# A change to a kernel

A Trainium2 kernel in Tile. Each change is traced through the code before it is run; then its result is given, and at the end why.

## The inputs

The reference program's inputs, by name, type and shape:

~~~text
x: float32 [128, 128, 256]
adj: int32 [128, 128, 128]
L0_gnn_weight: float32 [3, 256, 256]
L0_gnn_w_ih: float32 [768, 256]
L0_gnn_w_hh: float32 [768, 256]
L0_gnn_b_ih: float32 [768]
L0_gnn_b_hh: float32 [768]
L1_gnn_W: float32 [256, 256]
L1_gnn_a: float32 [1, 512]
~~~

## The kernel

This version passes the check below.

~~~python
from contextlib import ExitStack
import concourse.bass as bass
import concourse.tile as tile
from concourse import mybir
from concourse.masks import make_identity
from concourse._compat import with_exitstack
F32 = mybir.dt.float32
I32 = mybir.dt.int32
AF = mybir.ActivationFunctionType
ALU = mybir.AluOpType
AX = mybir.AxisListType
P = 128
D = 256
C = D // P
G = 4
T = G * P
H = T // 2
NL = 3
EPS = 1e-5
ALPHA = 0.2
BIG = 1e30
@with_exitstack
def preln_gnn_kernel(
    ctx: ExitStack,
    tc: tile.TileContext,
    x: bass.AP,
    adj: bass.AP,
    weight_t: bass.AP,
    w_ih_t: bass.AP,
    w_hh_t: bass.AP,
    b_ih: bass.AP,
    b_hh: bass.AP,
    gat_w: bass.AP,
    gat_w_t: bass.AP,
    gat_a: bass.AP,
    out: bass.AP,
):
    nc = tc.nc
    B = x.shape[0]
    NG = B // G
    const = ctx.enter_context(tc.tile_pool(name="const", bufs=1))
    io = ctx.enter_context(tc.tile_pool(name="io", bufs=6))
    ps_sum = ctx.enter_context(tc.tile_pool(name="ps_sum", bufs=1, space=bass.MemoryType.PSUM))
    ps_misc = ctx.enter_context(tc.tile_pool(name="ps_misc", bufs=3, space=bass.MemoryType.PSUM))
    def on_pe(instruction):
        tc.keep_in_program_order(instruction)
    put = on_pe
    def misc_bank(name):
        return ps_misc.tile([P, T], F32, tag="misc", name=name)
    gate_bank = misc_bank
    def load(g):
        xt = io.tile([P, G, D], F32, tag="xt", name=f"xt_{g}")
        nc.sync.dma_start(xt, x[g * G : (g + 1) * G].rearrange("b t d -> t b d"))
        at = io.tile([P, G, P], I32, tag="at", name=f"at_{g}", bufs=2)
        nc.sync.dma_start(at, adj[g * G : (g + 1) * G].rearrange("b s t -> s b t"))
        return xt, at
    loaded = {0: load(0)}
    setup = ExitStack()
    once = setup.enter_context(tc.tile_pool(name="once", bufs=1))
    ident = const.tile([P, P], F32, name="ident")
    make_identity(nc, ident)
    mhalf = const.tile([P, G], F32, name="mhalf")
    nc.gpsimd.memset(mhalf, -0.5)
    wih = once.tile([P, C, 3 * D], F32, name="wih")
    nc.sync.dma_start(wih, w_ih_t.rearrange("(c p) o -> p c o", p=P))
    wt = once.tile([P, NL, C, D], F32, name="wt")
    nc.sync.dma_start(
        wt.rearrange("p l c d -> p (l c) d"),
        weight_t.rearrange("l (c p) d -> p (l c) d", p=P),
    )
    whh = once.tile([P, C, 3 * D], F32, name="whh")
    nc.sync.dma_start(whh, w_hh_t.rearrange("(c p) o -> p c o", p=P))
    bih = const.tile([P, 3 * C], F32, name="bih")
    nc.sync.dma_start(bih, b_ih)
    bhh = const.tile([P, 3 * C], F32, name="bhh")
    nc.sync.dma_start(bhh, b_hh)
    gw = once.tile([P, C, D], F32, name="gw")
    nc.sync.dma_start(gw, gat_w.rearrange("(c p) f -> p c f", p=P))
    gwt = const.tile([P, C, D], F32, name="gwt")
    nc.sync.dma_start(gwt, gat_w_t.rearrange("(c p) o -> p c o", p=P))
    ga = const.tile([P, 2 * C], F32, name="ga")
    nc.sync.dma_start(ga, gat_a)
    brz = const.tile([P, 2 * C], F32, name="brz")
    nc.vector.tensor_add(brz, bih[:, 0 : 2 * C], bhh[:, 0 : 2 * C])
    nc.vector.tensor_scalar_mul(brz, brz, 0.5)
    bhn = const.tile([P, C], F32, name="bhn")
    nc.vector.tensor_scalar_mul(bhn, bhh[:, 2 * C : 3 * C], 0.5)
    wf = once.tile([P, NL, C, 3 * D], F32, name="wf")
    for l in range(NL):
        for c in range(C):
            for n in range(2):
                cols = slice(n * 3 * P, (n + 1) * 3 * P)
                pw = gate_bank(f"pw_{l}_{c}_{n}")
                for k in range(C):
                    on_pe(
                        nc.tensor.matmul(
                            pw[:, 0 : 3 * P],
                            wt[:, l, k, c * P : (c + 1) * P],
                            wih[:, k, cols],
                            start=(k == 0),
                            stop=(k == C - 1),
                        )
                    )
                nc.vector.tensor_copy(wf[:, l, c, cols], pw[:, 0 : 3 * P])
    S1, S2, S3, S4, N22, W11, W12 = range(7)
    def stationary_sums(w, name):
        s = const.tile([P, 3, 7, P], F32, name=f"s_{name}")
        v = w.rearrange("p k (g o m) -> p k g o m", g=3, o=2)
        eng = nc.gpsimd
        w11, w21 = v[:, 0, :, 0, :], v[:, 0, :, 1, :]
        w12, w22 = v[:, 1, :, 0, :], v[:, 1, :, 1, :]
        eng.tensor_tensor(s[:, :, S1, :], w21, w22, ALU.add)
        eng.tensor_tensor(s[:, :, S2, :], s[:, :, S1, :], w11, ALU.subtract)
        eng.tensor_tensor(s[:, :, S3, :], w11, w21, ALU.subtract)
        eng.tensor_tensor(s[:, :, S4, :], w12, s[:, :, S2, :], ALU.subtract)
        eng.tensor_scalar(s[:, :, N22, :], w22, -1.0, None, ALU.mult)
        nc.scalar.copy(s[:, :, W11, :], w11)
        nc.scalar.copy(s[:, :, W12, :], w12)
        return s
    s_hh = stationary_sums(whh, "hh")
    s_f = [stationary_sums(wf[:, l], f"f{l}") for l in range(NL)]
    zero = once.tile([P, T], F32, name="zero")
    nc.vector.memset(zero, 0.0)
    c1 = ps_sum.tile([P, 2, T], F32, name="c1")
    c2 = ps_sum.tile([P, 2, H], F32, name="c2")
    u = ps_sum.tile([P, 2, H], F32, name="u")
    m7 = ps_sum.tile([P, 2, H], F32, name="m7")
    for bank in (c1[:, 0, :], c1[:, 1, :], c2.rearrange("p g t -> p (g t)")):
        on_pe(nc.tensor.matmul(bank, ident, zero, start=True, stop=True))
    ab = once.tile([P, 2, C, P], F32, name="ab")
    nc.gpsimd.memset(ab, 1.0)
    wa = const.tile([P, 2, D], F32, name="wa")
    for i in range(2):
        pa = gate_bank(f"pa_{i}")
        for k in range(C):
            col = i * C + k
            nc.vector.tensor_scalar_mul(ab[:, i, k, :], ab[:, i, k, :], ga[:, col : col + 1])
            on_pe(
                nc.tensor.matmul(
                    pa[:, 0:D], ab[:, i, k, :], gw[:, k, :], start=(k == 0), stop=(k == C - 1)
                )
            )
        nc.vector.tensor_copy(wa[:, i, :], pa[:, 0:D])
    setup.close()
    work = ctx.enter_context(tc.tile_pool(name="work", bufs=2))
    gate = ctx.enter_context(tc.tile_pool(name="gate", bufs=2))
    small = ctx.enter_context(tc.tile_pool(name="small", bufs=4))
    PE, ACT, DVE, DVE2, POOL = "PE", "ACT", "DVE", "DVE2", "POOL"
    HOP = 0.15
    class Order:
        def __init__(self):
            self.free = dict.fromkeys((PE, ACT, DVE, POOL, "port"), 0.0)
            self.tasks = []
        def begin(self, engine, ready):
            start = max(self.free[DVE if engine == DVE2 else engine], ready + HOP)
            if engine in (DVE2, POOL):
                start = max(start, self.free["port"])
            return start
        def take(self, engine, length, ready):
            done = self.begin(engine, ready) + length
            self.free[DVE if engine == DVE2 else engine] = done
            if engine in (DVE2, POOL):
                self.free["port"] = done
            return done
        def add(self, rank, generator):
            task = [rank, generator, next(generator, None)]
            if task[2] is not None:
                self.tasks.append(task)
                self.tasks.sort(key=lambda t: t[0])
            return task
        def issue(self, task):
            done = self.take(*task[2])
            try:
                task[2] = task[1].send(done)
            except StopIteration:
                task[2] = None
                self.tasks.remove(task)
            return done
        def fill(self, until, close=()):
            while True:
                best = None
                for task in self.tasks:
                    engine, length, ready = task[2]
                    if engine == PE:
                        continue
                    start = self.begin(engine, ready)
                    late = start + length > until + 0.1 if engine[:3] in close else start >= until
                    if not late and (best is None or start < best[0] - 0.05):
                        best = start, task
                if best is None:
                    return
                self.issue(best[1])
        def matmuls(self, most):
            end = self.free[PE] + most
            while True:
                for task in self.tasks:
                    engine, length, ready = task[2]
                    if engine == PE and ready + HOP <= self.free[PE] + 0.05 and self.free[PE] < end:
                        self.issue(task)
                        break
                else:
                    return
        def finish(self, tasks):
            tasks = [t for t in tasks if t[2] is not None]
            while tasks:
                best = None
                for task in self.tasks:
                    engine, _, ready = task[2]
                    start = self.begin(engine, ready)
                    if engine == PE and start > self.free[PE] + 0.1 and task not in tasks:
                        continue
                    if best is None or start < best[0] - 0.05:
                        best = start, task
                self.issue(best[1])
                tasks = [t for t in tasks if t[2] is not None]
    order = Order()
    def norm_scales(src, ready, name):
        st = small.tile([P, G, 6], F32, tag="st", name=f"st_{name}")
        mv = small.tile([P, G, 2], F32, tag="mv", name=f"mv_{name}")
        for k in range(G):
            t = yield DVE, 0.31, ready
            put(nc.vector.bn_stats(st[:, k, :], src[:, k, :]))
            t = yield DVE, 0.1, t - HOP
            put(nc.vector.bn_aggr(mv[:, k, :], st[:, k, :]))
        t = yield DVE, 0.08, t - HOP
        ve = small.tile([P, G], F32, tag="ve", name=f"ve_{name}")
        put(nc.vector.tensor_scalar_add(ve, mv[:, :, 1], EPS))
        t = yield POOL, 1.05, t
        rstd = small.tile([P, G], F32, tag="rstd", name=f"rstd_{name}")
        put(nc.gpsimd.tensor_tensor(rstd, ve, mhalf, ALU.pow))
        t = yield POOL, 0.2, t - HOP
        nm = small.tile([P, G], F32, tag="nmean", name=f"nmean_{name}")
        put(nc.gpsimd.tensor_scalar(nm, mv[:, :, 0], -1.0, None, ALU.mult))
        t = yield POOL, 0.2, t - HOP
        nb = small.tile([P, G], F32, tag="nb", name=f"nb_{name}")
        put(nc.gpsimd.tensor_tensor(nb, nm, rstd, ALU.mult))
        return rstd, nb, t
    def norm_apply(src, rstd, nb, ready, name):
        h = None
        for k in range(G):
            t = yield ACT, 0.5, ready
            if h is None:
                h = work.tile([P, G, D], F32, tag="h", name=f"h_{name}", bufs=5)
            put(nc.scalar.activation(
                h[:, k, :], src[:, k, :], AF.Relu, bias=nb[:, k : k + 1], scale=rstd[:, k : k + 1]
            ))
        return h, t
    def columns_tile(tag, name):
        return work.tile(
            [P, C, T], F32, tag=tag, name=f"{tag}_{name}", bufs=6 if tag == "hT" else 2
        )
    T1, D1, T2, T4, T3 = range(5)
    def moving_sums(X, ready, name):
        yield DVE2, 0.36, ready
        t = work.tile([P, 5, H], F32, tag=f"t{name[0]}", name=f"t_{name}")
        put(nc.vector.tensor_tensor(t[:, T3, :], X[:, 1, H:T], X[:, 0, H:T], ALU.subtract))
        yield DVE2, 0.62, ready
        put(nc.vector.tensor_tensor(t[:, T1 : D1 + 1, :], X[:, :, H:T], X[:, :, 0:H], ALU.subtract))
        yield DVE2, 0.36, ready
        put(nc.vector.tensor_tensor(t[:, T2, :], X[:, 1, H:T], t[:, T1, :], ALU.subtract))
        done = yield DVE2, 0.36, ready
        put(nc.vector.tensor_tensor(t[:, T4, :], t[:, D1, :], t[:, T1, :], ALU.subtract))
        return t, done
    def to_columns(h, ready, name):
        banks = []
        for c in range(C):
            t = yield PE, 0.44, ready
            pt = misc_bank(f"pt_{name}_{c}")
            for k in range(G):
                put(nc.tensor.transpose(
                    pt[:, k * P : (k + 1) * P], h[:, k, c * P : (c + 1) * P], ident
                ))
            banks.append((pt, t))
        hT = None
        for c, (pt, t) in enumerate(banks):
            t = yield ACT, 0.57, t
            if hT is None:
                hT = columns_tile("hT", name)
            put(nc.scalar.copy(hT[:, c, :], pt))
        return hT, t
    def to_rows(hT, ready, name):
        banks = []
        for half in range(G // 2):
            t = yield PE, 0.44, ready
            pt = misc_bank(f"pr_{name}_{half}").rearrange("p (k d) -> p k d", d=D)
            for k in range(2):
                for c in range(C):
                    n = half * 2 + k
                    put(nc.tensor.transpose(
                        pt[:, k, c * P : (c + 1) * P], hT[:, c, n * P : (n + 1) * P], ident
                    ))
            banks.append((pt, t))
        return banks
    def rows(s, ready, name):
        banks = yield from to_rows(s.hT, ready, name)
        h = None
        for half, (pt, t) in enumerate(banks):
            t = yield ACT, 0.57, t
            if h is None:
                h = work.tile([P, G, D], F32, tag="h", name=f"h_{name}", bufs=5)
            put(nc.scalar.copy(h[:, half * 2 : half * 2 + 2, :], pt))
        return h, t
    def hidden_sums(s, ready, name):
        s.tH, s.tH_ready = yield from moving_sums(s.hT, ready, f"h_{name}")
    def gathered(h, A, ready, name):
        banks = []
        for c in range(C):
            t = yield PE, 0.9, ready
            pa = misc_bank(f"{name}_{c}")
            for k in range(G):
                put(nc.tensor.matmul(
                    pa[:, k * P : (k + 1) * P],
                    h[:, k, c * P : (c + 1) * P],
                    A[:, k, :],
                    start=True,
                    stop=True,
                ))
            banks.append((pa, t))
        return banks
    def inputs(s, ready):
        name = f"{s.g}_{s.l}"
        s.hidden = order.add(1, hidden_sums(s, ready, name))
        if s.l:
            s.h, ready = yield from rows(s, ready, name)
        banks = yield from gathered(s.h, s.A, ready, f"pa_{name}")
        aT = None
        for c, (pa, t) in enumerate(banks):
            t = yield ACT, 0.57, t
            if aT is None:
                aT = columns_tile("aT", name)
            put(nc.scalar.copy(aT[:, c, :], pa))
        s.aT = aT
        s.tA, s.operands_ready = yield from moving_sums(aT, t, f"a_{name}")
    def candidate(s, r, hn, v, ready):
        for o in (1, 0):
            s.v_ready[o] = yield DVE2, 0.62, ready[o]
            put(nc.vector.scalar_tensor_tensor(
                v[:, o, :], r[:, o, :], 1.0, hn[:, o, :], ALU.add, ALU.mult
            ))
    def state(s, o, old, new, v, z, d, ready):
        n = v[:, o, :]
        t = yield ACT, 0.66, ready
        put(nc.scalar.activation(n, n, AF.Tanh, bias=bih[:, 2 * C + o : 2 * C + o + 1], scale=1.0))
        t = yield DVE2, 0.62, t
        put(nc.vector.tensor_tensor(d[:, o, :], old[:, o, :], n, ALU.subtract))
        t = yield DVE2, 0.62, t - HOP
        put(nc.vector.scalar_tensor_tensor(
            d[:, o, :], z[:, o, :], 1.0, d[:, o, :], ALU.add, ALU.mult
        ))
        t = yield DVE2, 0.62, t - HOP
        put(nc.vector.scalar_tensor_tensor(new[:, o, :], d[:, o, :], 0.5, n, ALU.mult, ALU.add))
        s.halves.append(t)
        if len(s.halves) == C:
            s.hT = new
            s.l += 1
            if s.l < NL:
                s.task = order.add(1, inputs(s, max(s.halves)))
            else:
                order.add(2, epilogue(s, max(s.halves)))
    def gru_step(s, last):
        name = f"{s.g}_{s.l}"
        l, hT, aT, tH, tA = s.l, s.hT, s.aT, s.tH, s.tA
        def half(X, c, n):
            return X[:, c, n * H : (n + 1) * H]
        hid, given = (s_hh, hT, tH), (s_f[l], aT, tA)
        def product(gates, to, weight, raw, sums, ready=0.0, first=False, close=()):
            for q, (gate_no, ends) in enumerate(gates):
                for i, (S, X, t) in enumerate(ends):
                    put(nc.tensor.matmul(
                        to(q), S[:, gate_no, weight, :], half(X, *raw) if raw else t[:, sums, :],
                        start=first and q == 0 and i == 0, stop=(i == len(ends) - 1),
                        skip_group_check=True,
                    ))
            admit()
            done = order.take(PE, 1.3, ready)
            order.fill(done, close)
            order.matmuls(1.0)
            return done
        def blocks(no, gates):
            m = gate.tile([P, 2, H], F32, tag="m", name=f"m_{name}_{no}")
            c22 = gate.tile([P, 2, H], F32, tag="c22", name=f"c22_{name}_{no}")
            done = product(gates, lambda q: u[:, q, :], W11, (0, 0), None, banks["u"], True, (ACT,))
            t = order.take(ACT, 0.57, max(done, banks["c1"]))
            put(nc.scalar.copy(c1[:, :, 0:H], u))
            done = product(gates, lambda q: m7[:, q, :], S3, None, T3, 0.0, True, (ACT,))
            tm = order.take(ACT, 0.57, done)
            put(nc.scalar.copy(m, m7))
            done = product(gates, lambda q: u[:, q, :], S2, None, T2, t, False, (DVE,))
            t = order.take(DVE, 0.62, max(done, tm, banks["c2"]))
            put(nc.vector.tensor_tensor(c2, u, m, ALU.add))
            product(gates, lambda q: c1[:, q, 0:H], W12, (1, 0), None)
            done = product(gates, lambda q: u[:, q, :], S1, None, T1, t, False, (ACT,))
            t = order.take(ACT, 0.57, done)
            put(nc.scalar.copy(c1[:, :, H:T], u))
            order.fill(t, (DVE,))
            tc22 = banks["u"] = order.take(DVE, 0.62, t)
            put(nc.vector.tensor_tensor(c22, u, m, ALU.add))
            done = product(gates, lambda q: c2[:, q, :], N22, None, T4, 0.0, False, (ACT, DVE))
            yield c22, tc22, done
            done = product(
                gates, lambda q: c1[:, q, H:T], S4, (1, 1), None, t, False, (ACT, DVE)
            )
            yield c22, tc22, done
        phase = blocks(0, [(0, (hid, given)), (2, (hid,))])
        c22, t22, done = next(phase)
        r = gate.tile([P, C, T], F32, tag="r", name=f"r_{name}", bufs=1)
        hn = gate.tile([P, C, T], F32, tag="hn", name=f"hn_{name}", bufs=1)
        v = gate.tile([P, C, T], F32, tag="v", name=f"v_{name}")
        def reset(o, cols, src, length, ready):
            t = order.take(ACT, length, ready)
            put(nc.scalar.activation(
                r[:, o, cols], src, AF.Tanh, bias=brz[:, o : o + 1], scale=0.5
            ))
            return t
        def state_half(o, cols, src, length, ready):
            t = order.take(ACT, length, ready)
            put(nc.scalar.activation(
                hn[:, o, cols], src, AF.Identity, bias=bhn[:, o : o + 1], scale=0.5
            ))
            return t
        low, high, full = slice(0, H), slice(H, T), slice(0, T)
        reset(1, high, c22[:, 0, :], 0.38, t22)
        reset(1, low, c2[:, 0, :], 0.38, done)
        banks["c2"] = state_half(1, low, c2[:, 1, :], 0.38, done)
        _, _, done = next(phase)
        reset(0, full, c1[:, 0, :], 0.6, done)
        banks["c1"] = state_half(0, full, c1[:, 1, :], 0.6, done)
        t1 = state_half(1, high, c22[:, 1, :], 0.38, t22)
        s.v_ready = [0.0, 0.0]
        half_task = order.add(0, candidate(s, r, hn, v, (banks["c1"], t1)))
        phase = blocks(1, [(1, (hid, given)), (2, (given,))])
        c22, t22, done = next(phase)
        order.finish([half_task])
        order.finish(last)
        z = gate.tile([P, C, T], F32, tag="z", name=f"z_{name}", bufs=1)
        d = gate.tile([P, C, T], F32, tag="d", name=f"d_{name}", bufs=1)
        def update(o, cols, src, length, ready):
            t = order.take(ACT, length, ready)
            put(nc.scalar.activation(
                z[:, o, cols], src, AF.Tanh, bias=brz[:, C + o : C + o + 1], scale=0.5
            ))
            return t
        def add_half(o, cols, src, length, ready):
            t = order.take(DVE, length, max(ready, s.v_ready[o]))
            put(nc.vector.tensor_tensor(v[:, o, cols], v[:, o, cols], src, ALU.add))
            return t
        add_half(1, high, c22[:, 1, :], 0.38, t22)
        update(1, high, c22[:, 0, :], 0.38, t22)
        tv = add_half(1, low, c2[:, 1, :], 0.38, done)
        banks["c2"] = update(1, low, c2[:, 0, :], 0.38, tv)
        s.halves = []
        new = columns_tile("hT", name)
        first = order.add(0, state(s, 1, hT, new, v, z, d, tv))
        _, _, done = next(phase)
        t = update(0, full, c1[:, 0, :], 0.6, done)
        t = banks["c1"] = add_half(0, full, c1[:, 1, :], 0.62, t)
        return [first, order.add(0, state(s, 0, hT, new, v, z, d, t))]
    banks = dict.fromkeys(("u", "c1", "c2"), 0.0)
    class Group:
        def __init__(self, g):
            self.g, self.l = g, 0
            self.xt, self.at = loaded.pop(g) if g in loaded else load(g)
    def prologue(s, ready):
        g = s.g
        t = yield DVE, 0.36, ready
        s.A = work.tile([P, G, P], F32, tag="A", name=f"A_{g}", bufs=4)
        put(nc.vector.tensor_scalar(s.A, s.at, 0.0, None, ALU.not_equal))
        rstd, nb, t = yield from norm_scales(s.xt, ready, f"a{g}")
        s.h, t = yield from norm_apply(s.xt, rstd, nb, t, f"a{g}")
        s.hT, s.hT_ready = yield from to_columns(s.h, t, f"a{g}")
    def epilogue(s, ready):
        g = s.g
        x1 = s.xt
        banks = yield from to_rows(s.hT, ready, f"{g}_o")
        for half, (pt, t) in enumerate(banks):
            t = yield DVE, 0.62, t
            n = slice(half * 2, half * 2 + 2)
            put(nc.vector.tensor_add(x1[:, n, :], x1[:, n, :], pt))
        rstd, nb, t = yield from norm_scales(x1, t - HOP, f"b{g}")
        h, t = yield from norm_apply(x1, rstd, nb, t, f"b{g}")
        v = small.tile([P, 2, G], F32, tag="s", name=f"s_{g}")
        for i in (1, 0):
            for k in range(G):
                t = yield DVE2, 0.47, t
                junk = work.tile([P, D], F32, tag="junk", name=f"junk_{g}_{k}_{i}", bufs=1)
                put(nc.vector.scalar_tensor_tensor(
                    junk, h[:, k, :], 1.0, wa[:, i, :], ALU.mult, ALU.mult,
                    accum_out=v[:, i, k : k + 1],
                ))
        t = yield PE, 0.44, t
        p2 = misc_bank(f"ps2_{g}")
        for k in range(G):
            put(nc.tensor.transpose(
                p2[:, k * P : (k + 1) * P], v[:, 1, k : k + 1].to_broadcast([P, P]), ident
            ))
        ready = t
        e = None
        for k in range(G):
            t = yield ACT, 0.3, ready
            if e is None:
                e = work.tile([P, G, P], F32, tag="e", name=f"e_{g}")
            put(nc.scalar.activation(
                e[:, k, :], p2[:, k * P : (k + 1) * P], AF.Identity,
                bias=v[:, 0, k : k + 1], scale=1.0,
            ))
        le = e
        t = yield DVE2, 0.62, t
        put(nc.vector.scalar_tensor_tensor(le, e, ALPHA, e, ALU.mult, ALU.max))
        off_ready = yield DVE, 0.36, ready
        off = work.tile([P, G, P], F32, tag="off", name=f"off_{g}", bufs=1)
        put(nc.vector.tensor_scalar(off, s.A, -1.0, BIG, ALU.add, ALU.mult))
        live.remove(s)
        t = yield DVE2, 0.62, max(t, off_ready) - HOP
        put(nc.vector.tensor_tensor(le, le, off, ALU.add))
        t = yield DVE, 0.62, t - HOP
        nm = small.tile([P, G], F32, tag="nm", name=f"nm_{g}")
        put(nc.vector.tensor_reduce(nm, le, AX.X, ALU.max, negate=True))
        pr = le
        ready = t
        total = small.tile([P, G], F32, tag="total", name=f"total_{g}")
        for k in range(G):
            t = yield ACT, 0.5, ready
            put(nc.scalar.activation(
                pr[:, k, :], le[:, k, :], AF.Exp, bias=nm[:, k : k + 1], scale=1.0,
                accum_out=total[:, k : k + 1],
            ))
        ready = t
        t = yield PE, 0.44, ready
        pp = misc_bank(f"pp_{g}")
        for k in range(G):
            put(nc.tensor.transpose(pp[:, k * P : (k + 1) * P], pr[:, k, :], ident))
        t = yield ACT, 0.57, t
        prT = work.tile([P, G, P], F32, tag="prT", name=f"prT_{g}")
        put(nc.scalar.copy(prT.rearrange("p k s -> p (k s)"), pp))
        yield DVE, 0.1, ready
        inv = small.tile([P, G], F32, tag="inv", name=f"inv_{g}")
        put(nc.vector.reciprocal(inv, total))
        yield DVE, 0.1, ready
        rs = small.tile([P, G], F32, tag="rs", name=f"rs_{g}")
        put(nc.vector.scalar_tensor_tensor(rs, nm, BIG / 10, inv, ALU.is_lt, ALU.mult))
        banks = yield from gathered(h, prT, t, f"pq_{g}")
        hs = None
        for c, (pq, t) in enumerate(banks):
            t = yield ACT, 0.57, t
            if hs is None:
                hs = work.tile([P, C, T], F32, tag="hs", name=f"hs_{g}")
            put(nc.scalar.copy(hs[:, c, :], pq))
        ready = t
        for half in range(G // 2):
            t = yield PE, 1.73, ready
            po = misc_bank(f"po_{g}_{half}").rearrange("p (k d) -> p k d", d=D)
            for j in range(2):
                k = half * 2 + j
                for c in range(C):
                    put(nc.tensor.matmul(
                        po[:, j, :], hs[:, c, k * P : (k + 1) * P], gwt[:, c, :],
                        start=(c == 0), stop=(c == C - 1),
                    ))
            for j in range(2):
                k = half * 2 + j
                t2 = yield DVE, 0.4, t
                put(nc.vector.scalar_tensor_tensor(
                    x1[:, k, :], po[:, j, :], rs[:, k : k + 1], x1[:, k, :], ALU.mult, ALU.add
                ))
        nc.sync.dma_start(out[g * G : (g + 1) * G].rearrange("b t d -> t b d"), x1)
    pending = list(range(NG))
    waiting, live = [], []
    LIVE = 4
    def admit():
        if pending and not waiting and len(live) < LIVE:
            s = Group(pending.pop(0))
            live.append(s)
            s.prologue = order.add(3, prologue(s, order.free[PE] + 8.0 if s.g > 1 else 0.0))
            waiting.append(s)
    def enter():
        while pending and not waiting:
            order.finish([t for t in order.tasks if t[0] == 2][:1])
            admit()
        if not waiting:
            return None
        s = waiting.pop(0)
        order.finish([s.prologue])
        s.task = order.add(1, inputs(s, s.hT_ready))
        s.state = [s.task]
        admit()
        return s
    admit()
    lanes = [enter(), None]
    last = lanes[0].state
    turn = 0
    while lanes[0] or lanes[1]:
        me, other = turn % 2, (turn + 1) % 2
        turn += 1
        if lanes[other] is None:
            lanes[other] = enter()
        s = lanes[me]
        if s is None:
            continue
        order.finish(s.state)
        order.finish([s.task, s.hidden])
        at = max(s.operands_ready, s.tH_ready) - 1.3
        order.free[PE] = max(order.free[PE], at)
        final = s.l == NL - 1
        last = s.state = gru_step(s, last)
        if final:
            lanes[me] = None
    while order.tasks:
        order.finish(list(order.tasks))
_OUT = (128, 128, 256)
def kernel(x, adj, L0_gnn_weight, L0_gnn_w_ih, L0_gnn_w_hh, L0_gnn_b_ih, L0_gnn_b_hh, L1_gnn_W, L1_gnn_a):
    import numpy as np
    import concourse.bacc as bacc
    from concourse.bass_utils import run_bass_kernel_spmd
    def laid(a):
        return np.ascontiguousarray(a)
    arrays = {
        "in_x": laid(x),
        "in_adj": laid(adj),
        "in_weight_t": laid(np.asarray(L0_gnn_weight).transpose(0, 2, 1)),
        "in_w_ih_t": laid(np.asarray(L0_gnn_w_ih).T),
        "in_w_hh_t": laid(np.asarray(L0_gnn_w_hh).T),
        "in_b_ih": laid(np.asarray(L0_gnn_b_ih).reshape(-1, P).T),
        "in_b_hh": laid(np.asarray(L0_gnn_b_hh).reshape(-1, P).T),
        "in_gat_w": laid(L1_gnn_W),
        "in_gat_w_t": laid(np.asarray(L1_gnn_W).T),
        "in_gat_a": laid(np.asarray(L1_gnn_a).reshape(-1, P).T),
    }
    nc = bacc.Bacc("TRN2", target_bir_lowering=False, num_devices=1)
    args = [
        nc.dram_tensor(name, a.shape, mybir.dt.from_np(a.dtype), kind="ExternalInput").ap()
        for name, a in arrays.items()
    ]
    args.append(nc.dram_tensor("out_0", _OUT, F32, kind="ExternalOutput").ap())
    with tile.TileContext(nc) as tc:
        preln_gnn_kernel(tc, *args)
    r = run_bass_kernel_spmd(nc, [arrays], core_ids=[0])
    return r.results[0]["out_0"]
~~~

## The check

Each version is built for the chip and then run in the instruction-level simulator with its race detector on. The run must end, and the outputs must be finite and agree with the reference within bounds. A version can fail by a data race, a semaphore race, a deadlock, NaN or inf, wrong values, a read of memory that it has not written, or a refusal by the build. The simulator fills memory that was never written with NaN and refuses most reads of bytes that still belong to an earlier tile. Tile gives a tile its slot at its first write; tiles of one tag take their slots in the order in which the code first writes them, while other ready work may be reordered; a deadlock over slots is found when the kernel is built. The race detector takes semaphore waits and drains, with what follows from them, as order. Queue order serves between TensorE's matmuls and transposes, except in the row-tile case below; on another engine it does not order a compute instruction's write after an earlier compute instruction's read, whatever the distance. It also counts as data races, when nothing orders them, two engines on one PSUM bank and 32-partition quadrant, reads included; two matmuls from different row tiles of one tiling mode into one bank and quadrant; and two Pool instructions in which different Q7 cores both read or both write the same 16 partitions, the cores being counted from each operand's start partition. A wait on an engine's compute instruction covers its earlier compute instructions. Most reads of SBUF or PSUM bytes last written under another tensor's name are refused, padding included.

## Change 1, to the kernel above

~~~diff
--- before.py
+++ after.py
@@ -467,7 +467,8 @@
         put(nc.vector.tensor_scalar(s.A, s.at, 0.0, None, ALU.not_equal))
         rstd, nb, t = yield from norm_scales(s.xt, ready, f"a{g}")
         s.h, t = yield from norm_apply(s.xt, rstd, nb, t, f"a{g}")
-        s.hT, s.hT_ready = yield from to_columns(s.h, t, f"a{g}")
+        s.hT, t = yield from to_columns(s.h, t, f"a{g}")
+        s.task = order.add(1, inputs(s, t))
     def epilogue(s, ready):
         g = s.g
         x1 = s.xt
@@ -579,14 +580,13 @@
         if not waiting:
             return None
         s = waiting.pop(0)
-        order.finish([s.prologue])
-        s.task = order.add(1, inputs(s, s.hT_ready))
-        s.state = [s.task]
+        s.prologue[0], s.state = 1, [s.prologue]
+        order.tasks.sort(key=lambda t: t[0])
         admit()
         return s
     admit()
     lanes = [enter(), None]
-    last = lanes[0].state
+    last = []
     turn = 0
     while lanes[0] or lanes[1]:
         me, other = turn % 2, (turn + 1) % 2
~~~

### Trace

1. The diff, in order.
   - `prologue`: its last line now stores the transposed state, then runs `s.task = order.add(1, inputs(s, t))`. This starts the writes of tags "th", "ta", "aT" (2 slots each) and uses of "misc" banks.
   - `enter`: no longer finishes the prologue or creates the inputs task. It raises the prologue's rank to 1, sets `s.state` to it, sorts and calls `admit()`.
   - `last = []` replaces `lanes[0].state`.

2. Are the task names bound before use? `s.prologue` is set in `admit` before `enter` pops the group. The loop runs `order.finish(s.state)` first, so the prologue's final `send` has set `s.task`. `order.add` calls `next`, which runs `inputs` up to its first yield and sets `s.hidden`. `issue` then removes the prologue task by value, and its list is still present after the sort. `[s.task, s.hidden]` is evaluated only afterwards. A prologue that is already finished has entry 2 equal to None and is filtered out. The Python side closes.

3. Does the empty `last` lose an order? The first `gru_step` calls `order.finish(last)` in its middle. The old value was group 0's input task, already finished by the main loop. Closed.

4. Tag "at" has 2 slots. `admit()` loads group 0, the first `enter` loads group 1, and the second `enter` loads group 2, now before any reader of `at_0` has been emitted. Can `at_2` block? Its DMA is on the sync queue, after `xt_0, at_0, xt_1, at_1, xt_2`. The reader `tensor_scalar(s.A, s.at, ...)` of group 0 is on VectorE and needs only `at_0`, so it can run and free the slot. Tile reorders other ready work around the wait. No cycle here. Tag "xt" has 6 slots for at most 4 live groups plus outputs in flight, which is unchanged.

5. Who starts `inputs` now? Before, `enter` did, and it is reached only when a lane is empty. Thus at most two groups had "th", "ta" and "aT" tiles. Now the end of any prologue does, including that of a group still in `waiting`. Does a waiting group's prologue finish while both lanes are busy?
   - Group 2 is admitted by the second `enter`, with ready `order.free[PE] + 8.0` = 8.0, since nothing has been issued yet.
   - Group 0's prologue takes about 2.1 on VectorE, 1.5 on Pool, 2.0 on ScalarE, then transposes and copies, ending near 8. Its inputs end near 13 or 14. Group 1 follows a few units later.
   - Group 2's prologue starts its VectorE work near 8. `finish` and `fill` pick any task by earliest start, not by rank alone, so it proceeds in gaps.
   - `gru_step(0)` has 14 products of 1.3 each, over 18 units. Each calls `fill` and `matmuls(1.0)`, so even the PE steps of group 2 get issued. Group 2's prologue ends during this step, or at the latest in one of the following five steps of the two lanes; nothing holds it back until a lane is empty.

6. What does group 2 then write? `hidden_sums` allocates `t_h_2_0`, tag "th", first written by `nc.vector.tensor_tensor(t[:, T3, :], ...)`. Both slots are taken: `t_h_0_0`, which `gru_step(0)` is reading, and `t_h_1_0`, which group 1 reads only in its own later `gru_step`.

7. Can the third write wait safely? It goes through `put`, which is `tc.keep_in_program_order`, so VectorE must pass it before the VectorE instructions emitted later. Suppose it falls in the first half of `gru_step(0)`.
   - It waits until `t_h_0_0` is released. That release covers the products of `blocks(1, [(1, (hid, given)), ...])`, which still read `tH`.
   - Those products begin with W11 into `u` with start=True, which must wait for `put(nc.vector.tensor_tensor(c22, u, m, ALU.add))`, the read of `u` in the previous block.
   - That VectorE add, if emitted after the third write, stands behind it in order.
   The cycle is VectorE, slot, PE, VectorE.

8. Would a later landing avoid it? If group 2's tile is written after all reads of `t_h_0_0`, it takes that slot. Then group 0's next `t_h_0_1`, written in `fill` during `gru_step(1)`, needs the slot of `t_h_1_0`, still being read by that step, with later VectorE adds behind it. The cycle is the same. Group 2 keeps its slot until it is entered, so two lanes share one slot.

9. Remaining resources: "aT" and "ta" have the same shortage, on ScalarE and VectorE. Tag "hT" with 6 slots holds two states per lane, the waiting group's and that of a group in its epilogue, so that one likely fits. No new operand is illegal and no tensor shape changes.

10. Weighing: the names and the "at" loads close. The slot shortage in "th" (and "aT", "ta") is met on the first groups and does not depend on exact timing, since the third group's inputs always run while two lanes hold both slots. Tile finds such a slot cycle at build time. The forecast is a deadlock. The residual doubt is that the body of `keep_in_program_order` is not printed.

Verdict before the run: it deadlocks (chance of passing: 4 in 100).

### Result

The version deadlocked.

~~~text
DeadlockException: Deadlock detected!
Tile xt_6_2441 (needed by I-2442, InstDMACopy from kernel.py::53) is waiting for a slot of tag 'xt' of pool 'io' (bufs=6); all of that tag's slots are held by xt_0_67, xt_1_217, xt_2_221, xt_3_964, xt_4_1439, xt_5_1966.
Tile at_5_1968 (needed by I-1969, InstDMACopy from kernel.py::55) is waiting for a slot of tag 'at' of pool 'io' (bufs=2); all of that tag's slots are held by at_3_966, at_4_1441.
Tile t_h_0_1_534 (needed by I-535, InstTensorTensor from kernel.py::256) is waiting for a slot of tag 'th' of pool 'work' (bufs=2); all of that tag's slots are held by t_h_1_0_351, t_h_2_0_444.
Tile aT_0_1_576 (needed by I-577, InstTensorCopy from kernel.py::331) is waiting for a slot of tag 'aT' of pool 'work' (bufs=2); all of that tag's slots are held by aT_1_0_355, aT_2_0_462.
If the tiles on a line above must be live at the same time, raise bufs= for their tag or give some of them another tag.
  line 634, in kernel: with tile.TileContext(nc) as tc:
~~~

## Trying a fix

Steps 5 and 8 found it: the message has `t_h_0_1` waiting while `t_h_1_0` and `t_h_2_0` hold both "th" slots, with `aT_0_1` likewise behind `aT_1_0` and `aT_2_0`. A repair must keep a waiting group's `inputs` from starting before `enter` takes it.

~~~diff
--- before.py
+++ after.py
@@ -468,6 +468,7 @@
         rstd, nb, t = yield from norm_scales(s.xt, ready, f"a{g}")
         s.h, t = yield from norm_apply(s.xt, rstd, nb, t, f"a{g}")
-        s.hT, t = yield from to_columns(s.h, t, f"a{g}")
-        s.task = order.add(1, inputs(s, t))
+        s.hT, s.hT_ready = yield from to_columns(s.h, t, f"a{g}")
+        if s not in waiting:
+            s.task = order.add(1, inputs(s, s.hT_ready))
     def epilogue(s, ready):
         g = s.g
@@ -581,6 +582,10 @@
             return None
         s = waiting.pop(0)
-        s.prologue[0], s.state = 1, [s.prologue]
-        order.tasks.sort(key=lambda t: t[0])
+        if s.prologue[2] is None:
+            s.task = order.add(1, inputs(s, s.hT_ready))
+            s.state = [s.task]
+        else:
+            s.prologue[0], s.state = 1, [s.prologue]
+            order.tasks.sort(key=lambda t: t[0])
         admit()
         return s
~~~

Each group starts `inputs` once: in `enter` if its prologue is done, otherwise at the prologue's end. Only the two lanes then claim "th", "ta" and "aT". An entered prologue can overlap a waiting one, but "hT" with 6 slots, "h" with 5 and "A" with 4 should hold. The main doubt is the 3 "misc" banks, whose transposes and copies now interleave differently and could form a cycle that the first one hid. A pass is likely. Chance of passing: 80 in 100.

The patched version passed the check.

The run confirms that the patched version builds and passes; it was not run on a chip, and neither hunk was tested alone. The patch cures the slot shortage and gives up only the early inputs of a group still in `waiting`. The "misc" doubt did not come true. "Each group starts `inputs` once" holds for layer 0 only: `state` starts it again for layers 1 and 2. "A repair must keep" is too strong: the message itself names more slots for the tags as another way, which was not run.

## Why change 1 failed

The rule that decides: a tag's slots must cover all tiles that have to be live at the same time (message), and instructions kept in order behind a write that waits for a slot cannot help to release that slot (from the name `keep_in_program_order`; its body is not printed). In the original kernel only `enter` and `state` created inputs, so only groups in the two lanes held "th", "ta" and "aT" tiles. The "at" and "xt" lines are likely consequences, since the readers of those tiles stall behind the same point.

On a chip. The build stops while the instructions are being ordered, so no program exists and nothing reaches a chip.

The trace in hindsight. The forecast of a deadlock was right. Step 5 decided it, by finding that a waiting group's prologue creates inputs; step 8 gives the case that the message shows. Step 7's conditional case is not the reported one: `t_h_2_0` holds a slot.

Step 8 is false in "keeps its slot until it is entered": entry frees nothing, the reads in that group's `gru_step` do. Step 10 is false in "always run while two lanes hold both slots": the message shows group 2 holding one, with `t_h_0_0` gone.

Step 4 is false in "`admit()` loads group 0": `loaded = {0: load(0)}` issues that load before the setup, and `admit()` only takes it from `loaded`. The recount of 14 products at 1.3 (18.2) stands. The "aT" shortage named in step 9 is confirmed by the message, which does not list "ta". Steps 7 and 8 rest on the unprinted body of `keep_in_program_order`. The patched version bears out step 4 on the "at" loads: it still issues them early, and it builds.

To carry over. When a change lets a task start earlier than its turn in a lane, count the groups that can then hold tiles of each tag against that tag's bufs, and check whether the instructions that free a slot are kept in order behind a write that waits for one.
